# A change to a kernel

A Trainium2 kernel in Tile. Each change is traced through the code before it is run; then its result is given, and at the end why.

## The inputs

The reference program's inputs, by name, type and shape:

~~~text
x: float32 [8, 100, 512]
ctx_1024: float32 [8, 722, 512]
L0_attn_Wi: float32 [512, 512]
L0_attn_bi: float32 [512]
L0_attn_Wg: float32 [512, 512]
L0_attn_bg: float32 [512]
L0_attn_Wo: float32 [512, 512]
L0_attn_bo: float32 [512]
L0_xattn_gamma_media: float32 [512]
L0_xattn_beta_media: float32 [512]
L0_xattn_gamma_lat: float32 [512]
L0_xattn_beta_lat: float32 [512]
L0_xattn_Wq: float32 [512, 1024]
L0_xattn_bq: float32 [1024]
L0_xattn_Wkv: float32 [512, 2048]
L0_xattn_bkv: float32 [2048]
L0_xattn_Wo: float32 [1024, 512]
L0_xattn_bo: float32 [512]
L0_ffn_Wr: float32 [512, 8]
L0_ffn_br: float32 [8]
L0_ffn_W1: float32 [8, 512, 2048]
L0_ffn_W2: float32 [8, 2048, 512]
~~~

## The kernel

This version passes the check below. Parts that the changes do not touch are left out, as marked.

~~~python
from contextlib import ExitStack
import concourse.bass as bass
import concourse.tile as tile
from concourse import mybir
from concourse.masks import make_identity
from concourse._compat import with_exitstack
F32 = mybir.dt.float32
FR = mybir.dt.float32r
F16 = mybir.dt.float16
I32 = mybir.dt.int32
U32 = mybir.dt.uint32
AF = mybir.ActivationFunctionType
ALU = mybir.AluOpType
AX = mybir.AxisListType
PSUM = bass.MemoryType.PSUM
DRAM = bass.MemoryType.DRAM
P = 128
B, TQ, D = 8, 100, 512
NT = B * TQ
KD = D // P
M = 722
S = M + TQ
NKT = 7
H, DH = 8, 128
INNER = H * DH
NE, FF = 8, 2048
EPS = 1e-5
SCALE = DH ** -0.5
ROWS = H * TQ
NMORE = 6
HALF = 384, 416
NTT = 7
MANUAL = {mybir.EngineType.PE, mybir.EngineType.DVE, mybir.EngineType.Activation}
class Kern:
    def __init__(self, ctx, tc, io):
        self.tc, self.nc, self.io = tc, tc.nc, io
        nc = tc.nc
        self.const = ctx.enter_context(tc.tile_pool(name="const", bufs=1))
        self.dram = ctx.enter_context(tc.tile_pool(name="scratch", bufs=1, space=DRAM))
        self.ps = ctx.enter_context(tc.tile_pool(name="ps", bufs=2, space=PSUM))
        self.small = ctx.enter_context(tc.tile_pool(name="small", bufs=4))
        self.ident = self.const.tile([P, P], F32, name="ident")
        make_identity(nc, self.ident)
        self.nw = 0
        self.mhalf = self.const.tile([P, 8], F32, name="mhalf")
        nc.gpsimd.memset(self.mhalf, -0.5)
    def pools(self, st):
        return lambda n, bufs, side="left": st.enter_context(
            self.tc.tile_pool(name=n, bufs=bufs, side=side, reuse_waits="tile"))
    def big(self, name):
        return self.ps.tile([P, 2, 512], F32, tag="big", name=name)
    def acc(self, name):
        return self.ps.tile([P, 512], F32, tag="acc", name=name)
    def tr(self, name):
        return self.ps.tile([P, 4, P], F32, tag="tr", name=name)
    def split(self, hi, lo, src):
        self.nc.scalar.copy(hi, src)
        self.nc.vector.tensor_tensor(lo, src, hi.bitcast(F32), ALU.subtract)
    def mm3(self, out, pairs):
        n = len(pairs)
        for i, ((ah, al), (bh, bl)) in enumerate(pairs):
            self.nc.tensor.matmul(out, al, bh, start=(i == 0), stop=False)
            self.nc.tensor.matmul(out, ah, bl, start=False, stop=False)
            self.nc.tensor.matmul(out, ah, bh, start=False, stop=(i == n - 1))
    def rows_bcast(self, pool, src, n, parts, name):
        t = pool.tile([parts, n], F32, name=name)
        self.nc.sync.dma_start(t, src.rearrange("(o n) -> o n", o=1).to_broadcast([parts, n]))
        return t
    def rstd(self, out, var, n, parts):
        self.nc.vector.tensor_scalar(out, var, EPS, None, ALU.add)
        self.nc.gpsimd.tensor_tensor(out, out, self.mhalf[:parts, :n], ALU.pow)
    def stats(self, mv, src, parts):
        st = self.small.tile([P, 6], F32, tag="st", name="st")
        self.nc.vector.bn_stats(st[:parts], src)
        self.nc.vector.bn_aggr(mv, st[:parts])
    def norm(self, out, src, parts, act=False):
        mv = self.small.tile([P, 2], F32, tag="mv", name="mv")[:parts]
        r = self.small.tile([P, 1], F32, tag="r", name="r")[:parts]
        self.stats(mv, src, parts)
        self.rstd(r, mv[:, 1:2], 1, parts)
        if act:
            self.nc.vector.scalar_tensor_tensor(mv[:, 0:1], mv[:, 0:1], -1.0, r, ALU.mult, ALU.mult)
            self.nc.scalar.activation(out, src, AF.Identity, bias=mv[:, 0:1], scale=r)
        else:
            self.nc.vector.tensor_scalar(out, src, mv[:, 0:1], r, ALU.subtract, ALU.mult)
    def norm_affine(self, out, src, g, b, parts):
        mv = self.small.tile([P, 2], F32, tag="mv", name="mv")[:parts]
        r = self.small.tile([P, 1], F32, tag="r", name="r")[:parts]
        self.stats(mv, src, parts)
        self.rstd(r, mv[:, 1:2], 1, parts)
        self.nc.vector.scalar_tensor_tensor(out, src, mv[:, 0:1], g, ALU.subtract, ALU.mult)
        self.nc.vector.scalar_tensor_tensor(out, out, r, b, ALU.mult, ALU.add)
    def transpose_split(self, hi, lo, src, parts, name):
        t = self.tr(name)
        for k in range(KD):
            self.nc.tensor.transpose(t[:, k, :parts], src[:, k * P:(k + 1) * P], self.ident[:parts, :parts])
        self.split(hi, lo, t[:, :, :parts])
    def weight(self, raws, splits, src, name):
        i = self.nw
        self.nw += 1
        raw = raws[i % len(raws)].tile([P, 4, 512], F32, tag="wraw", name=name + "_raw")
        self.nc.sync.dma_start(raw, src)
        sp = splits[i % len(splits)]
        hi = sp.tile([P, 4, 512], FR, tag="whi", name=name + "_hi")
        lo = sp.tile([P, 4, 512], FR, tag="wlo", name=name + "_lo")
        self.split(hi, lo, raw)
        return hi, lo
    def phase_ab(self, cst):
        nc, tc, io = self.nc, self.tc, self.io
        self.x1d = self.dram.tile([B, TQ, D], F32, name="x1d")
        self.lnd = self.dram.tile([2, B, TQ, D], F32, name="lnd")
        self.lntd = self.dram.tile([2, B, P, KD, TQ], F32, name="lntd")
        self.qpd = [self.dram.tile([P, KD, 4, ROWS], F32, name=f"qpd{i}") for i in range(2)]
        with ExitStack() as st:
            pool = self.pools(st)
            one, t2, wp = pool("ab1", 1), pool("abt", 3), pool("abw", 3)
            a2s, ast = st.enter_context(ExitStack()), st.enter_context(ExitStack())
            a2 = self.pools(a2s)("a2", 2, "right")
            wa = self.pools(ast)("wa", 1, "right")
            def col(src, n, name):
                t = one.tile([P, n], F32, name=name)
                nc.scalar.dma_start(t, src.rearrange("(t p) -> p t", p=P), allow_slow_non_contiguous=True)
                return t
            def piece(w, et, name):
                raw = wp.tile([P, KD, 256], F32, tag="wraw", name=name + "_raw")
                nc.sync.dma_start(raw, io[w][:, et * 256:(et + 1) * 256].rearrange("(k p) e -> p k e", p=P))
                t = [wa.tile([P, KD, 256], FR, name=f"{name}_{i}") for i in range(2)]
                nc.scalar.copy(t[0], raw)
                (nc.gpsimd if name == "wg0" else nc.vector).tensor_tensor(t[1], raw, t[0].bitcast(F32), ALU.subtract)
                return t
            def weight(src, name):
                hi = wp.tile([P, 4, 512], FR, tag="whi", name=name + "_hi")
                lo = wp.tile([P, 4, 512], FR, tag="wlo", name=name + "_lo")
                for i in range(2):
                    raw = wp.tile([P, 2, 512], F32, tag="wraw", name=f"{name}_raw{i}")
                    k = slice(2 * i, 2 * i + 2)
                    nc.sync.dma_start(raw, src[:, k, :])
                    self.split(hi[:, k, :], lo[:, k, :], raw)
                return hi, lo
            xnT = [one.tile([P, KD, NT], FR, tag=f"T{i}", name=f"xnT{i}") for i in range(2)]
            def load_x(p):
                x = a2.tile([TQ, 2, D], F32, tag="x", name=f"x{p}")
                nc.sync.dma_start(x, io["x"][2 * p:2 * p + 2].rearrange("b t d -> t b d"))
                return x
            def norm_x(p, x):
                for j in range(2):
                    b = 2 * p + j
                    xn = a2.tile([TQ, D], F32, tag="xn", name=f"xn{b}")
                    self.norm(xn, x[:, j, :], TQ, act=p > 1)
                    c = slice(b * TQ, (b + 1) * TQ)
                    self.transpose_split(xnT[0][:, :, c], xnT[1][:, :, c], xn, TQ, f"xnp{b}")
            xs = [load_x(0), load_x(1)]
            bg, bi = col(io["bg"], 4, "bg"), col(io["bi"], 4, "bi")
            norm_x(0, xs[0])
            wg = [piece("WgT", 0, "wg0")]
            wi = [piece("WiT", 0, "wi0")]
            norm_x(1, xs[1])
            wg.append(piece("WgT", 1, "wg1"))
            wi.append(piece("WiT", 1, "wi1"))
            xs = [load_x(2), load_x(3)]
            wo = weight(io["WoT"].rearrange("(k p) e -> p k e", p=P), "wo")
            bq = col(io["bq"], H, "bq")
            bo = self.rows_bcast(one, io["bo"], D, TQ, "bo")
            gl = self.rows_bcast(one, io["gl"], D, TQ, "gl")
            bl = self.rows_bcast(one, io["bl"], D, TQ, "bl")
            self.gm = self.rows_bcast(self.const, io["gm"], D, P, "gm")
            self.bm = self.rows_bcast(self.const, io["bm"], D, P, "bm")
            hT = [[t2.tile([P, 2, NT], FR, tag=f"h{i}", name=f"hT{i}_{p}") for i in range(2)] for p in range(2)]
            def gates(hf, et):
                c = slice(hf * 400, hf * 400 + 400)
                e = slice(et % 2 * P, (et % 2 + 1) * P)
                pt = self.big(f"ug{hf}{et}")
                for i, w in ((1, wg[et // 2]), (0, wi[et // 2])):
                    self.mm3(pt[:, i, :400], [((w[0][:, k, e], w[1][:, k, e]), (xnT[0][:, k, c], xnT[1][:, k, c])) for k in range(KD)])
                g = a2.tile([P, 2, 400], F32, tag="g", name=f"g{hf}{et}")
                g, u = g[:, 0, :], g[:, 1, :]
                nc.scalar.activation(g, pt[:, 1, :400], AF.Sigmoid, bias=bg[:, et:et + 1])
                nc.vector.tensor_scalar(u, g, -1.0, 1.0, ALU.mult, ALU.add)
                nc.vector.scalar_tensor_tensor(u, pt[:, 0, :400], bi[:, et:et + 1], u, ALU.add, ALU.mult)
                nc.vector.memset(g.rearrange("p (b t) -> p b t", t=TQ)[:, :, 0:1], 0.0)
                h = a2.tile([P, 400], F32, tag="h", name=f"h{hf}{et}")
                nc.vector.tensor_tensor_scan(h, g, u, 0.0, ALU.mult, ALU.add)
                t = hT[et // 2]
                self.split(t[0][:, et % 2, c], t[1][:, et % 2, c], h)
            lnT = []
            def latents(b):
                if not lnT:
                    lnT.extend(one.tile([P, KD, NT], FR, tag=f"T{i}", name=f"lnT{i}") for i in range(2))
                c = slice(b * TQ, (b + 1) * TQ)
                x = a2.tile([TQ, D], F32, tag="xr", name=f"xr{b}")
                nc.sync.dma_start(x, io["x"][b])
                nc.gpsimd.tensor_tensor(x, x, bo, ALU.add)
                o = self.acc(f"o{b}")
                self.mm3(o[:TQ], [((hT[k // 2][0][:, k % 2, c], hT[k // 2][1][:, k % 2, c]), (wo[0][:, k, :], wo[1][:, k, :])) for k in range(KD)])
                nc.vector.tensor_tensor(x, x, o[:TQ], ALU.add)
                nc.sync.dma_start(self.x1d[b], x)
                y = a2.tile([TQ, D], F32, tag="y", name=f"lat{b}")
                self.norm(y, x, TQ, act=True)
                self.norm_affine(y, y, gl, bl, TQ)
                return y
            def latents2(b, y):
                c = slice(b * TQ, (b + 1) * TQ)
                self.transpose_split(lnT[0][:, :, c], lnT[1][:, :, c], y, TQ, f"lnp{b}")
                t0 = a2.tile([TQ, D], FR, tag="ln0", bufs=1, name=f"ln0_{b}")
                t1 = a2.tile([TQ, D], FR, tag="ln1", bufs=1, name=f"ln1_{b}")
                nc.scalar.copy(t0, y)
                nc.gpsimd.tensor_tensor(t1, y, t0.bitcast(F32), ALU.subtract)
                for i, t in ((0, t0), (1, t1)):
                    nc.sync.dma_start(self.lnd[i, b], t.bitcast(F32))
                    nc.sync.dma_start(self.lntd[i, b], lnT[i][:, :, c].bitcast(F32))
            wqk = {}
            qTs = {}
            def qk_weights(hh):
                cw = slice(hh * 512, hh * 512 + 512)
                wqk[hh] = (weight(io["Wq"][:, cw].rearrange("(k p) e -> p k e", p=P), f"wq{hh}"),
                           weight(io["WkT"][cw, :].rearrange("(h p) d -> p h d", p=P), f"wk{hh}"))
            def q_heads(hp, hf):
                if hf == 0:
                    qTs[hp] = [t2.tile([P, 2, NT], FR, tag=f"h{i}", name=f"qT{i}_{hp}") for i in range(2)]
# ... lines 220 to 229 left out
            def q_keys(hp, hf):
                c = slice(hf * 400, hf * 400 + 400)
                w, q = wqk[hp // 2][1], qTs[hp]
                for dt in range(KD):
                    d = slice(dt * P, (dt + 1) * P)
                    if dt % 2:
                        pt = [self.acc(f"qp{hp}{dt}{hf}{j}") for j in range(2)]
                    else:
                        pt = self.big(f"qp{hp}{dt}{hf}")
                        pt = [pt[:, j, :] for j in range(2)]
                    stg = sp.tile([P, 4, 2, TQ], F32, tag="s", name=f"stg{hp}{dt}{hf}")
                    for j in range(2):
                        h = (2 * hp + j) % 4
                        self.mm3(pt[j][:, :400], [((w[0][:, h, d], w[1][:, h, d]), (q[0][:, j, c], q[1][:, j, c]))])
                    for j in range(2):
                        eng = nc.scalar.copy if j else nc.vector.tensor_copy
                        eng(stg[:, :, j, :], pt[j][:, :400].rearrange("p (b q) -> p b q", q=TQ))
                    nc.sync.dma_start(self.qpd[hf][:, dt, :, hp * 200:(hp + 1) * 200], stg.rearrange("p b j q -> p b (j q)"))
            gates(0, 0)
            gates(0, 1)
            norm_x(2, xs[0])
            gates(0, 2)
            norm_x(3, xs[1])
            gates(0, 3)
            ys = {}
            for b in range(4):
                gates(1, b)
                if b > 1:
                    latents2(b - 2, ys[b - 2])
                ys[b] = latents(b)
            ast.close()
            sp = pool("stg", 5)
            qk_weights(0)
            ys[4] = latents(4)
            latents2(2, ys[2])
            ys[5] = latents(5)
            latents2(3, ys[3])
            q_heads(0, 0)
            ys[6] = latents(6)
            latents2(4, ys[4])
            ys[7] = latents(7)
            q_heads(1, 0)
            latents2(5, ys[5])
            q_keys(0, 0)
            latents2(6, ys[6])
            q_keys(1, 0)
            latents2(7, ys[7])
            a2s.close()
            self.media(cst)
            self.load(0)
            q_heads(0, 1)
            q_heads(1, 1)
# ... lines 282 to 294 left out
            self.prep(0, 5)
            q_heads(3, 1)
            q_keys(3, 0)
            q_keys(3, 1)
    def media(self, cst):
        pool = self.pools(cst)
        self.xta, self.rawp = pool("cxta", 1, "right"), pool("craw", 8, "right")
        self.raws, self.xts = {}, {}
    def load_rows(self, b):
        for kt in range(6):
            n = min(P, M - kt * P)
            self.raws[b, kt] = self.rawp.tile([P, D], F32, tag="raw", name=f"raw{b}_{kt}")
            self.nc.sync.dma_start(self.raws[b, kt][:n], self.io["ctx"][b, kt * P:kt * P + n, :])
    def load_latents(self, b):
        self.xts[b] = [(self.xtb if b % 2 else self.xta).tile([P, KD, S], FR, tag=f"xt{i}", name=f"xt{i}_{b}") for i in range(2)]
        for i in range(2):
            self.nc.sync.dma_start(self.xts[b][i][:, :, M:].bitcast(F32), self.lntd[i, b])
    def load(self, b):
        self.load_latents(b)
        self.load_rows(b)
    def media_norm(self, b, kt):
        n = min(P, M - kt * P)
        x = self.raws[b, kt][:n]
        self.norm_affine(x, x, self.gm[:n], self.bm[:n], n)
    def media_turn(self, b, kt):
        n = min(P, M - kt * P)
        c = slice(kt * P, kt * P + n)
        self.transpose_split(self.xts[b][0][:, :, c], self.xts[b][1][:, :, c], self.raws[b, kt][:n], n, f"xp{b}_{kt}")
    def prep(self, b, kt):
        self.media_norm(b, kt)
        self.media_turn(b, kt)
    def phase_c(self, cst):
        nc, tc, io = self.nc, self.tc, self.io
        self.otd = [self.dram.tile([P, KD, H, n], F32, name=f"otd{i}") for i, n in enumerate(HALF)]
        with ExitStack() as st:
            pool = self.pools(st)
            ap = pool("ca", 3, "right")
            self.xtb, qp, two, xnp, one = pool("cxtb", 1), pool("cq", 2), pool("c2", 2), pool("cxn", 9), pool("c1", 1)
            self.init_slots(one)
            groups = [(0, (128, 128)), (256, (128, 128)), (512, (128, 128, 32))]
            raws, xts, xns = self.raws, self.xts, {}
            def keys(b, kt):
                if kt == 6:
                    n = S - 6 * P
                    t = xnp.tile([P, D], FR, tag="x6", bufs=2, name=f"x6_{b}")
# ... lines 340 to 342 left out
                    xns[b, kt] = t
                    return
                t = [xnp.tile([P, D], FR, tag=f"xn{i}", name=f"xn{i}_{b}_{kt}") for i in range(2)]
                xns[b, kt] = t
# ... lines 347 to 351 left out
            def keys_low(b, kt):
                if kt < 6:
                    n = min(P, M - kt * P)
                    t = xns[b, kt]
                    nc.vector.tensor_tensor(t[1][:n], raws.pop((b, kt))[:n], t[0][:n].bitcast(F32), ALU.subtract)
            def queries(u):
                b, (r0, rows) = u // 3, groups[u % 3]
                n = sum(rows)
                raw = qp.tile([P, KD, 288], F32, tag="qraw", bufs=2, name=f"qraw{u}")
                nc.sync.dma_start(raw[:, :, :n], self.qpd[b // 4][:, :, b % 4, r0:r0 + n])
                t = qp.tile([P, KD, 576], FR, tag="q", name=f"q_{u}")
                nc.scalar.copy(t[:, :, :n], raw[:, :, :n])
                nc.vector.tensor_tensor(t[:, :, 320:], raw[:, :, :256], t[:, :, :256].bitcast(F32), ALU.subtract)
                if n > 256:
                    nc.vector.tensor_tensor(t[:, :, 288:320], raw[:, :, 256:], t[:, :, 256:288].bitcast(F32), ALU.subtract)
                return t
            class Rows:
                def __init__(me, u, j, at):
                    me.u, me.j, me.at, me.n = u, j, at, groups[u % 3][1][j]
                    me.c = slice(j * P, j * P + me.n)
                def products(me):
# ... lines 373 to 386 left out
                    me.a = ap.tile([P, 950], F32, tag="a", name=f"a{u}_{j}")
                    nc.gpsimd.memset(me.a[:n, S:S + P].rearrange("p (i c) -> p i c", i=2)[:, :, :10], 0.0)
                def fold_high(me):
                    n = me.n
                    nc.scalar.copy(me.a[:n, :S], me.s[n:2 * n])
                def fold_low(me):
                    n = me.n
                    nc.vector.tensor_tensor(me.a[:n, :S], me.s[:n], me.a[:n, :S], ALU.add)
                    me.s = me.a[:, :S]
                def max(me):
                    n = me.n
                    me.mx = self.small.tile([P, 1], F32, tag="mx", name="mx")[:n]
                    me.sm = self.small.tile([P, 1], F32, tag="sm", name="sm")[:n]
                    nc.vector.tensor_reduce(me.mx, me.s[:n], AX.X, ALU.max)
                    nc.vector.tensor_scalar(me.mx, me.mx, -SCALE, None, ALU.mult)
                def exp(me):
                    nc.scalar.activation(me.a[:me.n, :S], me.s[:me.n], AF.Exp, bias=me.mx, scale=SCALE, accum_out=me.sm)
                def divide(me):
                    n, a = me.n, me.a
                    nc.vector.reciprocal(me.sm, me.sm)
                    nc.scalar.mul(a[:n, :S], a[:n, :S], me.sm)
                    nc.gpsimd.tensor_copy(a[:n, 832:832 + S - 6 * P], a[:n, 6 * P:S])
                def turn(me):
                    n = me.n
                    me.t = {}
                    for k0, k1 in ((0, 4), (4, 7)) if n == P else ((0, 7),):
                        t = self.tr(f"at{me.u}_{me.j}_{k0}")
                        if n < P:
                            t = t.rearrange("p k n -> p (k n)")[:, :NKT * n].rearrange("p (k n) -> p k n", n=n)
                        for k in range(k0, k1):
                            nc.tensor.transpose(t[:, k - k0, :n], me.a[:n, k * P:(k + 1) * P], self.ident[:n, :n])
                        me.t[k0] = t[:, :k1 - k0, :n]
                def high(me, k0, k1):
                    nc.scalar.copy(me.at[0][:, k0:k1, me.c], me.t[k0])
                def low(me, k0, k1):
                    nc.vector.tensor_tensor(me.at[1][:, k0:k1, me.c], me.t[k0], me.at[0][:, k0:k1, me.c].bitcast(F32), ALU.subtract)
                def put(me, k0, k1):
                    me.high(k0, k1)
                    me.low(k0, k1)
            class Values:
                def __init__(me, u, at):
                    me.u, me.at, me.b, me.n = u, at, u // 3, sum(groups[u % 3][1])
                    me.ot = two.tile([P, KD, 288], F32, tag="ot", name=f"ot{u}")
                    me.o = {}
                def products(me, dt):
                    at, n = me.at, me.n
                    d = slice(dt * P, (dt + 1) * P)
                    o = me.o[dt] = self.acc(f"o{me.u}_{dt}")[:, :n]
                    for kt in range(6):
                        x = xns[me.b, kt]
                        nc.tensor.matmul(o, x[1][:, d], at[0][:, kt, :n], start=(kt == 0), stop=False)
                        nc.tensor.matmul(o, x[0][:, d], at[1][:, kt, :n], start=False, stop=False)
                        nc.tensor.matmul(o, x[0][:, d], at[0][:, kt, :n], start=False, stop=False)
                    x = xns[me.b, 6]
                    nc.tensor.matmul(o, x[:118, d], at[0][:118, 6, :n], start=False, stop=False)
                    nc.tensor.matmul(o, x[:54, d], at[1][:54, 6, :n], start=False, stop=True)
                def copy(me, dt):
                    (nc.scalar.copy if dt % 2 else nc.vector.tensor_copy)(me.ot[:, dt, :me.n], me.o[dt])
                    if dt == KD - 1:
                        me.store()
# ... lines 447 to 470 left out
                def products(me, dt):
                    pass
                copy = products
            class Norms:
                def __init__(me, u):
                    b = u // 3 + 1
                    me.tiles = [(raws[b, kt], min(P, M - kt * P)) for kt in range(u % 3 * 2, u % 3 * 2 + 2)] if b < B else []
                def stats(me):
                    if not me.tiles:
                        return
                    me.mv = self.small.tile([P, 2, 2], F32, tag="mv2", name="mv2")
                    me.r = self.small.tile([P, 2], F32, tag="r2", name="r2")
                    st = self.small.tile([P, 2, 6], F32, tag="st2", name="st2")
                    n = min(n for x, n in me.tiles)
                    for i, (x, n) in enumerate(me.tiles):
                        nc.vector.bn_stats(st[:n, i, :], x[:n])
                    for i, (x, n) in enumerate(me.tiles):
                        nc.vector.bn_aggr(me.mv[:n, i, :], st[:n, i, :])
                    if n == P:
                        self.rstd(me.r, me.mv[:, :, 1], 2, P)
                    else:
                        for i, (x, n) in enumerate(me.tiles):
                            self.rstd(me.r[:n, i:i + 1], me.mv[:n, i, 1:2], 1, n)
                def center(me):
                    for i, (x, n) in enumerate(me.tiles):
                        nc.vector.scalar_tensor_tensor(x[:n], x[:n], me.mv[:n, i, 0:1], self.gm[:n], ALU.subtract, ALU.mult)
                def scale(me):
                    for i, (x, n) in enumerate(me.tiles):
                        nc.vector.scalar_tensor_tensor(x[:n], x[:n], me.r[:n, i:i + 1], self.bm[:n], ALU.mult, ALU.add)
            def turn_media(u, i):
                b = u // 3 + 1
                if b < B:
                    self.media_turn(b, u % 3 * 2 + i)
            def unit(u, v, norm):
# ... lines 505 to 512 left out
                at = [two.tile([P, NKT, 288], FR, tag=f"at{i}", name=f"at{i}_{u}") for i in range(2)]
                r = [Rows(u, j, at) for j in range(len(groups[u % 3][1]))]
                kts = ((0, 1, 2), (3, 4, 5, 6), ())[u % 3]
                for kt in kts:
                    keys(b, kt)
                norm.scale()
                norm = Norms(u + 1)
                r[0].products()
                r[0].max()
# ... lines 522 to 528 left out
                if len(r) == 2:
                    v.products(0)
                    r[0].turn()
                    r[0].high(0, 4)
                    r[1].divide()
# ... lines 534 to 536 left out
                else:
# ... lines 538 to 540 left out
                    v.products(0)
                    r[0].turn()
                    r[2].fold_low()
                    r[2].max()
# ... lines 545 to 551 left out
                if len(r) == 3:
                    r[2].divide()
                norm.stats()
                r[1].turn()
                r[1].put(0, 4)
                r[1].put(4, 7)
                v.copy(1)
                norm.center()
                v.products(2)
                if u + 1 < 3 * B:
                    qs[u + 1] = queries(u + 1)
                if len(r) == 3:
                    r[2].turn()
                    r[2].put(0, 7)
                turn_media(u, 0)
# ... lines 567 to 571 left out
                if len(r) == 3:
                    turn_media(u, 1)
                return at, norm
            qs = {0: queries(0)}
            v = Nothing()
            self.load_rows(1)
            norm = Norms(0)
            norm.stats()
            norm.center()
            with tc.manual_schedule(engines=MANUAL):
                for u in range(3 * B):
                    at, norm = unit(u, v, norm)
                    v = Values(u, at)
                for dt in range(KD):
                    v.products(dt)
                    v.copy(dt)
    def load_consts(self):
        nc, io, c = self.nc, self.io, self.const
        bv = c.tile([P, H], F32, name="bv")
        nc.sync.dma_start(bv, io["bv"].rearrange("(t p) -> p t", p=P), allow_slow_non_contiguous=True)
        wr = c.tile([P, KD, NE], F32, name="wr")
        nc.sync.dma_start(wr, io["Wr"].rearrange("(k p) e -> p k e", p=P), allow_slow_non_contiguous=True)
        self.dense_consts = bv, wr, self.rows_bcast(c, io["box"], D, P, "box"), self.rows_bcast(c, io["br"], NE, P, "br")
    def init_slots(self, one):
        nc = self.nc
        W, NO = D + 4, 6
        self.xsd = self.dram.tile([NE * P, W], F32, name="xsd")
        self.xod = self.dram.tile([NO * P, W], F32, name="xod")
        empty = one.tile([P, W], F32, name="empty")
        nc.gpsimd.memset(empty, 0.0)
        nc.gpsimd.memset(empty[:, D + 1:D + 2].bitcast(U32), 4 * NT)
        self.empty = empty
    def fill_slots(self, i):
        if i < NE:
            self.nc.sync.dma_start(self.xsd[i * P:(i + 1) * P, :], self.empty)
        elif i < NE + 6:
            self.nc.sync.dma_start(self.xod[(i - NE) * P:(i - NE + 1) * P, :], self.empty)
    def phase_de(self):
        nc, tc, io = self.nc, self.tc, self.io
        NO, W = 6, D + 4
        with ExitStack() as st:
            pool = self.pools(st)
            raws, splits = [], []
            for i in range(4):
                if i < 2:
                    raws.append(pool(f"er{i}", 1))
                splits.append(pool(f"es{i}", 1))
            one = pool("e1", 1)
            self.nw = 0
            eo = one.tile([1, NO], I32, name="eo")
            nov = one.tile([1, 1], I32, name="nov")
            xs = one.tile([P, NTT, W], F32, name="xs")
            slot = one.tile([P, NTT], U32, name="slot")
            self.oslot = one.tile([P, NTT], U32, name="oslot")
            wp = (raws, splits)
            more = st.enter_context(ExitStack())
            self.dense(wp, xs, slot, eo, nov, more)
            self.experts(wp, xs, slot, eo, nov)
    def dense(self, wp, xs, slot, eo, nov, more):
        nc, tc, io = self.nc, self.tc, self.io
        W, NO, V = D + 4, 6, nc.vector
        with ExitStack() as st:
            pool = self.pools(st)
            orp, op = self.pools(more)("dor", 4, "right"), self.pools(more)("dop", 2, "right")
            d1, two, small = pool("d1", 1), pool("d2", 2), self.small
            def load(i):
                half, h = i // H, i % H
                n = HALF[half]
                raws[half, h] = orp.tile([P, KD, HALF[1]], F32, tag="oraw", name=f"oraw{half}{h}")[:, :, :n]
                nc.sync.dma_start(raws[half, h], self.otd[half][:, :, h, :])
            def weight(i, src, name):
                raw = wp[0][i % 2].tile([P, 4, 512], F32, tag="wraw", name=name + "_raw")
                nc.sync.dma_start(raw, src)
                hi = wp[1][i].tile([P, 4, 512], FR, tag="whi", name=name + "_hi")
                lo = wp[1][i].tile([P, 4, 512], FR, tag="wlo", name=name + "_lo")
                return raw, hi, lo
            def weight_high(w):
                for i in range(2):
                    k = slice(2 * i, 2 * i + 2)
                    nc.scalar.copy(w[1][:, k], w[0][:, k])
            def weight_low(w, eng):
                for i in range(4):
                    eng.tensor_tensor(w[2][:, i], w[0][:, i], w[1][:, i].bitcast(F32), ALU.subtract)
            raws = {}
            for i in range(4):
                load(i)
            wv = [weight(i, io["Wv"][:, i * 512:(i + 1) * 512].rearrange("(k p) e -> p k e", p=P), f"wv{i}") for i in range(2)]
            wo = [weight(2 + i, io["Wox"][i * 512:(i + 1) * 512, :].rearrange("(h p) d -> p h d", p=P), f"wox{i}") for i in range(2)]
            bv, wr, box, br = self.dense_consts
            iot = d1.tile([P, NE], F32, name="iot")
            nc.gpsimd.iota(iot, [[1, NE]], base=0, channel_multiplier=0, allow_small_or_imprecise_dtypes=True)
            tok = d1.tile([P, NTT], U32, name="tok")
            nc.gpsimd.iota(tok, [[P, NTT]], base=0, channel_multiplier=1)
            nc.gpsimd.tensor_copy(xs[:, :, D + 1].bitcast(U32), tok)
            tri = d1.tile([P, P], F16, name="tri")
            ones = d1.tile([P, P], F16, name="ones")
            nc.gpsimd.memset(ones, 1.0)
            nc.gpsimd.affine_select(tri, ones, [[1, P]], ALU.is_ge, 0.0, base=0, channel_multiplier=-1)
            oh = d1.tile([P, NTT, NE], F16, name="oh")
            cum = d1.tile([P, NTT, NE], F16, name="cum")
            t7 = lambda n, dt=F32: d1.tile([P, NTT], dt, name=n)
            eid, rank = t7("eid"), t7("rank")
            for t in (oh, cum, eid, rank):
                nc.gpsimd.memset(t, 0.0)
            ovs, ots, acc, ox, xrT, ys, lgs, e128 = {}, {}, {}, {}, {}, {}, {}, {}
            rows = lambda t: min(P, NT - t * P)
            def turn_in(half, h):
                n, src = HALF[half], raws.pop((half, h))
                t = ots[half, h] = [op.tile([P, KD, HALF[1]], FR, tag=f"ot{i}", name=f"ots{i}_{half}{h}")[:, :, :n] for i in range(2)]
                nc.scalar.copy(t[0], src)
                for eng, k in ((nc.gpsimd, slice(3, 4)), (V, slice(0, 3))):
                    eng.tensor_tensor(t[1][:, k], src[:, k], t[0][:, k].bitcast(F32), ALU.subtract)
                if half * H + h + 4 < 2 * H:
                    load(half * H + h + 4)
            def values(half, h):
                e = slice(h % 4 * P, (h % 4 + 1) * P)
                w, f = wv[h // 4], ots.pop((half, h))
                a = acc[half, h] = self.acc(f"ov{half}{h}")[:, :HALF[half]]
                self.mm3(a, [((w[1][:, k, e], w[2][:, k, e]), (f[0][:, k, :], f[1][:, k, :])) for k in range(KD)])
            def values_out(half, h):
                hp, j, n = h // 2, h % 2, HALF[half]
                if j == 0:
                    ovs[half, hp] = [two.tile([P, 2, HALF[1]], FR, tag=f"ov{i}", bufs=6, name=f"ov{i}_{half}{hp}")[:, :, :n] for i in range(2)]
                ov, a = ovs[half, hp], acc.pop((half, h))
                nc.scalar.activation(ov[0][:, j, :], a, AF.Identity, bias=bv[:, h:h + 1])
                V.scalar_tensor_tensor(ov[1][:, j, :], a, bv[:, h:h + 1], ov[0][:, j, :].bitcast(F32), ALU.add, ALU.subtract)
            def project(t, between=None):
                half, n = int(t > 2), rows(t)
                ov = [ovs[half, i] for i in range(4)]
                c = slice(t * P - half * HALF[0], t * P - half * HALF[0] + n)
                x = two.tile([P, D], F32, tag="x1", name=f"x1_{t}")
                nc.sync.dma_start(x[:n], self.x1d.rearrange("b t d -> (b t) d")[t * P:t * P + n, :])
                nc.gpsimd.tensor_tensor(x[:n], x[:n], box[:n], ALU.add)
                ps = self.big(f"ox{t}")
                ox[t] = ps, x
                a = ps[:n, 0, :]
                for h in range(H):
                    v, w = ov[h // 2], wo[h // 4]
                    for i, (m, g) in enumerate(((1, 0), (0, 1), (0, 0))):
                        nc.tensor.matmul(a, v[m][:, h % 2, c], w[1 + g][:, h % 4, :], start=(h == i == 0), stop=(h == H - 1 and i == 2))
                    for f in (between or {}).get(h, ()):
                        f()
            def add(t):
                n, (ps, x) = rows(t), ox[t]
                row = xs[:n, t, :]
                V.tensor_tensor(row[:, :D], x[:n], ps[:n, 0, :], ALU.add)
                mv = small.tile([P, 2], F32, tag="mv", name="mv")[:n]
                self.stats(mv, row[:, :D], n)
                self.rstd(row[:, D + 3:], mv[:, 1:2], 1, n)
                y = ys[t] = two.tile([P, D], F32, tag="y", name=f"y{t}")
                V.tensor_scalar(y[:n], row[:, :D], mv[:, 0:1], row[:, D + 3:], ALU.subtract, ALU.mult)
                V.scalar_tensor_tensor(row[:, D + 2:D + 3], mv[:, 0:1], -1.0, row[:, D + 3:], ALU.mult, ALU.mult)
            def turn(t):
                n, y = rows(t), ys.pop(t)
                ps = self.tr(f"xr{t}")
                for k in range(KD):
                    nc.tensor.transpose(ps[:, k, :n], y[:n, k * P:(k + 1) * P], self.ident[:n, :n])
                xrT[t] = two.tile([P, KD, P], F32, tag="xrT", name=f"xrT{t}")
                nc.scalar.copy(xrT[t][:, :, :n], ps[:, :, :n])
            def logits(t):
                n, x = rows(t), xrT.pop(t)
                lgs[t] = ox[t][0][:, 1, :] if t < 3 else self.acc(f"lg{t}")
                lg = lgs[t][:n, :NE]
                for k in range(KD):
                    nc.tensor.matmul(lg, x[:, k, :n], wr[:, k, :], start=(k == 0), stop=(k == KD - 1))
            def choose(t):
                n = rows(t)
                pr = small.tile([P, NE], F32, tag="pr", name="pr")[:n]
                V.tensor_tensor(pr, lgs[t][:n, :NE], br[:n], ALU.add)
                nc.scalar.activation(pr, pr, AF.Sigmoid)
                m8 = small.tile([P, 8], F32, tag="m8", name="m8")[:n]
                i8 = small.tile([P, 8], U32, tag="i8", name="i8")[:n]
                V.max_with_indices(m8, i8, pr)
                V.tensor_copy(eid[:n, t:t + 1], i8[:, 0:1])
                V.tensor_scalar(oh[:n, t, :], iot[:n], eid[:n, t:t + 1], None, ALU.is_equal)
                if t + 1 < NTT:
                    V.tensor_tensor(cum[:n, t + 1, :], cum[:n, t, :], oh[:n, t, :], ALU.add)
                e128[t] = small.tile([P, 1], F32, tag="e128", name="e128")[:n]
                V.tensor_scalar(e128[t], eid[:n, t:t + 1], float(P), None, ALU.mult)
                nc.gpsimd.tensor_copy(xs[:n, t, D:D + 1], m8[:, 0:1])
            def count(t):
                n = rows(t)
                pk = lgs[t][:n, NE:2 * NE]
                nc.tensor.matmul(pk, tri[:n, :n], oh[:n, t, :], start=True, stop=False)
                nc.tensor.matmul(pk, ones[:, :n], cum[:, t, :], start=False, stop=True)
            def place(t):
                n, pk = rows(t), lgs.pop(t)[:rows(t), NE:2 * NE]
                junk = small.tile([P, NE], F32, tag="junk", name="junk")[:n]
                far = small.tile([P, 1], F32, tag="far", name="far")[:n]
                r = rank[:n, t:t + 1]
                V.scalar_tensor_tensor(junk, pk, -1.0, oh[:n, t, :], ALU.add, ALU.mult, accum_out=r)
                V.tensor_scalar(far, r, float(P), 65536.0, ALU.is_ge, ALU.mult)
                V.scalar_tensor_tensor(slot[:n, t:t + 1], far, r, e128.pop(t), ALU.add, ALU.add)
                nc.gpsimd.indirect_dma_start(
                    out=self.xsd[:, :], out_offset=bass.IndirectOffsetOnAxis(ap=slot[:n, t:t + 1], axis=0),
                    in_=xs[:n, t, :], in_offset=None, bounds_check=NE * P - 1, oob_is_err=False)
            def head(half, h):
                values(half, h)
                nh = half * H + h + 2
                if nh < 2 * H:
                    turn_in(nh // H, nh % H)
                values_out(half, h)
            with tc.manual_schedule(engines=MANUAL):
                weight_high(wv[0])
                weight_low(wv[0], V)
                turn_in(0, 0)
                turn_in(0, 1)
                weight_high(wv[1])
                weight_low(wv[1], nc.gpsimd)
                for h in range(H):
                    head(0, h)
                    if h == 2:
                        weight_high(wo[0])
                        weight_low(wo[0], nc.gpsimd)
                    if h == 4:
                        weight_high(wo[1])
                        weight_low(wo[1], V)
                head(1, 0)
                project(0)
                head(1, 1)
                add(0)
                project(1)
                turn(0)
                head(1, 2)
                logits(0)
                add(1)
                choose(0)
                head(1, 3)
                count(0)
                place(0)
                turn(1)
                project(2)
                logits(1)
                choose(1)
                head(1, 4)
                add(2)
                head(1, 5)
                count(1)
                place(1)
                turn(2)
                head(1, 6)
                logits(2)
                choose(2)
                head(1, 7)
                project(3, {4: [lambda: count(2), lambda: place(2)]})
                add(3)
                project(4, {5: [lambda: turn(3)], 7: [lambda: logits(3)]})
                choose(3)
                add(4)
                project(5, {3: [lambda: count(3), lambda: place(3)], 5: [lambda: turn(4)], 7: [lambda: logits(4)]})
                choose(4)
                add(5)
                project(6, {4: [lambda: count(4), lambda: place(4)], 7: [lambda: turn(5), lambda: logits(5)]})
                add(6)
                choose(5)
                count(5)
                place(5)
                turn(6)
                logits(6)
                choose(6)
                count(6)
                place(6)
            more.close()
            wp[0].extend(self.pools(more)(f"er{2 + i}", 1, "right") for i in range(NMORE))
            self.nw = 4
            tot = self.acc("total")[:, :NE]
            nc.tensor.matmul(tot, ones, cum[:, NTT - 1, :], start=True, stop=False)
            nc.tensor.matmul(tot, ones, oh[:, NTT - 1, :], start=False, stop=True)
            sel = d1.tile([P, NTT, NE], F32, name="sel")
            t8 = lambda n, dt=F32: d1.tile([P, NE], dt, name=n)
# ... lines 842 to 849 left out
            c6 = d1.tile([1, NO, NE], F32, name="c6")
            nc.gpsimd.iota(c6, [[1, NO], [0, NE]], base=0, channel_multiplier=0, allow_small_or_imprecise_dtypes=True)
            V.tensor_tensor(c6, inc[0:1].rearrange("p (o e) -> p o e", o=1).to_broadcast([1, NO, NE]), c6, ALU.is_le)
            ef = d1.tile([1, NO], F32, name="ef")
# ... lines 854 to 866 left out
    def experts(self, wp, xs, slot, eo, nov):
        nc, tc, io = self.nc, self.tc, self.io
        W = D + 4
        with ExitStack() as st:
            pool = self.pools(st)
            two, three = pool("x2", 2), pool("x3", 3)
            loaded = {}
            rows = {}
            def fetch(i):
                x = two.tile([P, W], F32, tag="xb", bufs=4, name=f"xb{i}")
                src = self.xsd[i * P:(i + 1) * P, :] if i < NE else self.xod[(i - NE) * P:(i - NE + 1) * P, :]
                nc.sync.dma_start(x, src)
                rows[i] = x
            def begin(i):
                xT = [two.tile([P, KD, P], FR, tag=f"bT{j}", name=f"bT{j}_{i}") for j in range(2)]
                x, y = rows[i], two.tile([P, D], F32, tag="bn", name=f"bn{i}")
                nc.scalar.activation(y, x[:, :D], AF.Identity, bias=x[:, D + 2:D + 3], scale=x[:, D + 3:])
                self.transpose_split(xT[0], xT[1], y, P, f"bx{i}")
                return xT
            def block(i, e, xT, nxt):
                x = rows.pop(i)
                w1 = io["W1"][e] if isinstance(e, int) else io["W1"][bass.ds(e, 1)].rearrange("o d f -> (o d) f")
                w2 = io["W2"][e] if isinstance(e, int) else io["W2"][bass.ds(e, 1)].rearrange("o d f -> (o d) f")
                hT, hs, out = {}, {}, None
                def turn(c):
                    t = [two.tile([P, 4, P], FR, tag=f"hT{c}{j}", bufs=1, name=f"hT{j}_{i}_{c}") for j in range(2)]
                    self.transpose_split(t[0], t[1], hs[c], P, f"hx{i}_{c}")
                    hT[c] = t
                if nxt is not None:
                    fetch(nxt)
                for c in range(4):
# ... lines 898 to 902 left out
                    hs[c] = three.tile([P, 512], F32, tag="h", name=f"h{i}_{c}")
                    nc.scalar.activation(hs[c], a, AF.Gelu)
                    if c:
                        turn(c - 1)
                    if c == 2 and nxt is not None:
                        out = begin(nxt)
                y = self.acc(f"y{i}")
                for c in range(4):
                    w = self.weight(*wp, w2[c * 512:(c + 1) * 512, :].rearrange("(k p) d -> p k d", p=P), f"w2_{i}_{c}")
                    if c == 1:
                        turn(3)
                    for k in range(4):
                        ah, al, bh, bl = hT[c][0][:, k, :], hT[c][1][:, k, :], w[0][:, k, :], w[1][:, k, :]
# ... lines 916 to 919 left out
                nc.gpsimd.indirect_dma_start(
                    out=io["out"][:, :], out_offset=bass.IndirectOffsetOnAxis(ap=x.bitcast(U32)[:, D + 1:D + 2], axis=0),
                    in_=x[:, :D], in_offset=None, bounds_check=NT - 1, oob_is_err=False)
                return out
            sp = [mybir.EngineType.SP]
            expert = lambda j: nc.values_load(eo[0:1, j:j + 1], engines=sp, min_val=0, max_val=NE - 1)
            fetch(0)
            st = begin(0)
            for i in range(NE + 2):
                if i == 1:
                    for t in range(NTT):
                        n = min(P, NT - t * P)
                        nc.gpsimd.indirect_dma_start(
                            out=self.xod[:, :], out_offset=bass.IndirectOffsetOnAxis(ap=self.oslot[:n, t:t + 1], axis=0),
                            in_=xs[:n, t, :], in_offset=None, bounds_check=6 * P - 1, oob_is_err=False)
                st = block(i, i if i < NE else expert(i - NE), st, i + 1 if i < NE + 1 else None)
            more = nc.values_load(nov[0:1, 0:1], min_val=0, max_val=6)
            with tc.If(more > 2):
                for j in range(2, 6):
                    fetch(NE + j)
                    block(NE + j, expert(j), begin(NE + j), None)
@with_exitstack
def kernel_body(ctx: ExitStack, tc: tile.TileContext, io):
    k = Kern(ctx, tc, io)
    with ExitStack() as cst:
        k.phase_ab(cst)
        k.phase_c(cst)
    k.phase_de()
    return k
def kernel(**inputs):
    import numpy as np
# ... lines 951 to 954 left out
    host = {
# ... lines 956 to 958 left out
        "WoT": a["L0_attn_Wo"].T, "bo": a["L0_attn_bo"],
        "gm": a["L0_xattn_gamma_media"], "bm": a["L0_xattn_beta_media"],
        "gl": a["L0_xattn_gamma_lat"], "bl": a["L0_xattn_beta_lat"],
        "Wq": a["L0_xattn_Wq"], "bq": a["L0_xattn_bq"],
# ... lines 963 to 968 left out
    arrays, io = {}, {}
    for name, v in host.items():
        v = np.ascontiguousarray(v)
        arrays["in_" + name] = v
        io[name] = nc.dram_tensor("in_" + name, v.shape, mybir.dt.from_np(v.dtype), kind="ExternalInput").ap()
    io["out"] = nc.dram_tensor("out", (NT, D), F32, kind="ExternalOutput").ap()
# ... lines 975 to 979 left out
~~~

## The check

Each version is built for the chip and then run in the instruction-level simulator with its race detector on. The run must end, and the outputs must be finite and agree with the reference within bounds. A version can fail by a data race, a semaphore race, a deadlock, NaN or inf, wrong values, a read of memory that it has not written, or a refusal by the build. The simulator fills memory that was never written with NaN and refuses most reads of bytes that still belong to an earlier tile. Tile gives a tile its slot at its first write; tiles of one tag take their slots in the order in which the code first writes them, while other ready work may be reordered; a deadlock over slots is found when the kernel is built. The race detector takes semaphore waits and drains, with what follows from them, as order. Queue order serves between TensorE's matmuls and transposes, except in the row-tile case below; on another engine it does not order a compute instruction's write after an earlier compute instruction's read, whatever the distance. It also counts as data races, when nothing orders them, two engines on one PSUM bank and 32-partition quadrant, reads included; two matmuls from different row tiles of one tiling mode into one bank and quadrant; and two Pool instructions in which different Q7 cores both read or both write the same 16 partitions, the cores being counted from each operand's start partition. A wait on an engine's compute instruction covers its earlier compute instructions. Most reads of SBUF or PSUM bytes last written under another tensor's name are refused, padding included.

## Change 1, to the kernel above

~~~diff
--- before.py
+++ after.py
@@ -163,8 +163,6 @@
             bo = self.rows_bcast(one, io["bo"], D, TQ, "bo")
             gl = self.rows_bcast(one, io["gl"], D, TQ, "gl")
             bl = self.rows_bcast(one, io["bl"], D, TQ, "bl")
-            self.gm = self.rows_bcast(self.const, io["gm"], D, P, "gm")
-            self.bm = self.rows_bcast(self.const, io["bm"], D, P, "bm")
             hT = [[t2.tile([P, 2, NT], FR, tag=f"h{i}", name=f"hT{i}_{p}") for i in range(2)] for p in range(2)]
             def gates(hf, et):
                 c = slice(hf * 400, hf * 400 + 400)
@@ -298,7 +296,9 @@
             q_keys(3, 1)
     def media(self, cst):
         pool = self.pools(cst)
-        self.xta, self.rawp = pool("cxta", 1, "right"), pool("craw", 8, "right")
+        self.xta, self.rawp, gb = pool("cxta", 1, "right"), pool("craw", 8, "right"), pool("cgb", 1, "right")
+        self.gm = self.rows_bcast(gb, self.io["gm"], D, P, "gm")
+        self.bm = self.rows_bcast(gb, self.io["bm"], D, P, "bm")
         self.raws, self.xts = {}, {}
     def load_rows(self, b):
         for kt in range(6):
@@ -632,7 +632,7 @@
         W, NO, V = D + 4, 6, nc.vector
         with ExitStack() as st:
             pool = self.pools(st)
-            orp, op = self.pools(more)("dor", 4, "right"), self.pools(more)("dop", 2, "right")
+            orp, op = self.pools(more)("dor", 3, "right"), self.pools(more)("dop", 3, "right")
             d1, two, small = pool("d1", 1), pool("d2", 2), self.small
             def load(i):
                 half, h = i // H, i % H
@@ -653,7 +653,7 @@
                 for i in range(4):
                     eng.tensor_tensor(w[2][:, i], w[0][:, i], w[1][:, i].bitcast(F32), ALU.subtract)
             raws = {}
-            for i in range(4):
+            for i in range(3):
                 load(i)
             wv = [weight(i, io["Wv"][:, i * 512:(i + 1) * 512].rearrange("(k p) e -> p k e", p=P), f"wv{i}") for i in range(2)]
             wo = [weight(2 + i, io["Wox"][i * 512:(i + 1) * 512, :].rearrange("(h p) d -> p h d", p=P), f"wox{i}") for i in range(2)]
@@ -673,7 +673,7 @@
             eid, rank = t7("eid"), t7("rank")
             for t in (oh, cum, eid, rank):
                 nc.gpsimd.memset(t, 0.0)
-            ovs, ots, acc, ox, xrT, ys, lgs, e128 = {}, {}, {}, {}, {}, {}, {}, {}
+            ovs, ots, acc, ox, xrT, mvs, ys, lgs, e128 = {}, {}, {}, {}, {}, {}, {}, {}, {}
             rows = lambda t: min(P, NT - t * P)
             def turn_in(half, h):
                 n, src = HALF[half], raws.pop((half, h))
@@ -681,8 +681,8 @@
                 nc.scalar.copy(t[0], src)
                 for eng, k in ((nc.gpsimd, slice(3, 4)), (V, slice(0, 3))):
                     eng.tensor_tensor(t[1][:, k], src[:, k], t[0][:, k].bitcast(F32), ALU.subtract)
-                if half * H + h + 4 < 2 * H:
-                    load(half * H + h + 4)
+                if half * H + h + 3 < 2 * H:
+                    load(half * H + h + 3)
             def values(half, h):
                 e = slice(h % 4 * P, (h % 4 + 1) * P)
                 w, f = wv[h // 4], ots.pop((half, h))
@@ -718,7 +718,11 @@
                 mv = small.tile([P, 2], F32, tag="mv", name="mv")[:n]
                 self.stats(mv, row[:, :D], n)
                 self.rstd(row[:, D + 3:], mv[:, 1:2], 1, n)
-                y = ys[t] = two.tile([P, D], F32, tag="y", name=f"y{t}")
+                mvs[t] = mv
+            def normal(t):
+                n, mv = rows(t), mvs.pop(t)
+                row = xs[:n, t, :]
+                y = ys[t] = two.tile([P, D], F32, tag="y", bufs=1, name=f"y{t}")
                 V.tensor_scalar(y[:n], row[:, :D], mv[:, 0:1], row[:, D + 3:], ALU.subtract, ALU.mult)
                 V.scalar_tensor_tensor(row[:, D + 2:D + 3], mv[:, 0:1], -1.0, row[:, D + 3:], ALU.mult, ALU.mult)
             def turn(t):
@@ -726,7 +730,7 @@
                 ps = self.tr(f"xr{t}")
                 for k in range(KD):
                     nc.tensor.transpose(ps[:, k, :n], y[:n, k * P:(k + 1) * P], self.ident[:n, :n])
-                xrT[t] = two.tile([P, KD, P], F32, tag="xrT", name=f"xrT{t}")
+                xrT[t] = two.tile([P, KD, P], F32, tag="xrT", bufs=1, name=f"xrT{t}")
                 nc.scalar.copy(xrT[t][:, :, :n], ps[:, :, :n])
             def logits(t):
                 n, x = rows(t), xrT.pop(t)
@@ -765,12 +769,20 @@
                 nc.gpsimd.indirect_dma_start(
                     out=self.xsd[:, :], out_offset=bass.IndirectOffsetOnAxis(ap=slot[:n, t:t + 1], axis=0),
                     in_=xs[:n, t, :], in_offset=None, bounds_check=NE * P - 1, oob_is_err=False)
-            def head(half, h):
+            def head(half, h, between=()):
                 values(half, h)
-                nh = half * H + h + 2
+                for f in between[:1]:
+                    f()
+                nh = half * H + h + 3
                 if nh < 2 * H:
                     turn_in(nh // H, nh % H)
+                for f in between[1:]:
+                    f()
                 values_out(half, h)
+            def norm(t):
+                return [lambda: add(t), lambda: normal(t)]
+            def settle(t):
+                return [lambda: count(t), lambda: place(t)]
             with tc.manual_schedule(engines=MANUAL):
                 weight_high(wv[0])
                 weight_low(wv[0], V)
@@ -778,9 +790,10 @@
                 turn_in(0, 1)
                 weight_high(wv[1])
                 weight_low(wv[1], nc.gpsimd)
+                turn_in(0, 2)
                 for h in range(H):
                     head(0, h)
-                    if h == 2:
+                    if h == 1:
                         weight_high(wo[0])
                         weight_low(wo[0], nc.gpsimd)
                     if h == 4:
@@ -788,45 +801,41 @@
                         weight_low(wo[1], V)
                 head(1, 0)
                 project(0)
-                head(1, 1)
-                add(0)
-                project(1)
-                turn(0)
-                head(1, 2)
-                logits(0)
-                add(1)
+                head(1, 1, norm(0))
+                project(1, {5: [lambda: turn(0)], 7: [lambda: logits(0)]})
                 choose(0)
+                head(1, 2, norm(1))
                 head(1, 3)
-                count(0)
-                place(0)
                 turn(1)
-                project(2)
-                logits(1)
+                project(2, {2: settle(0), 7: [lambda: logits(1)]})
                 choose(1)
-                head(1, 4)
-                add(2)
+                head(1, 4, norm(2))
                 head(1, 5)
+                turn(2)
                 count(1)
                 place(1)
-                turn(2)
                 head(1, 6)
                 logits(2)
                 choose(2)
                 head(1, 7)
-                project(3, {4: [lambda: count(2), lambda: place(2)]})
+                project(3, {5: settle(2)})
                 add(3)
-                project(4, {5: [lambda: turn(3)], 7: [lambda: logits(3)]})
+                normal(3)
+                project(4, {6: [lambda: turn(3)], 7: [lambda: logits(3)]})
                 choose(3)
                 add(4)
-                project(5, {3: [lambda: count(3), lambda: place(3)], 5: [lambda: turn(4)], 7: [lambda: logits(4)]})
+                normal(4)
+                project(5, {4: settle(3), 6: [lambda: turn(4)], 7: [lambda: logits(4)]})
                 choose(4)
                 add(5)
-                project(6, {4: [lambda: count(4), lambda: place(4)], 7: [lambda: turn(5), lambda: logits(5)]})
+                normal(5)
+                project(6, {4: settle(4), 6: [lambda: turn(5)], 7: [lambda: logits(5)]})
                 add(6)
                 choose(5)
+                normal(6)
+                turn(6)
                 count(5)
                 place(5)
-                turn(6)
                 logits(6)
                 choose(6)
                 count(6)
~~~

### Trace

1. Hunks in order.
   - `phase_ab`: the `gm` and `bm` rows no longer live in `const`.
   - `media`: a new right pool `cgb` (bufs 1) holds them, 2048 bytes each.
   - `dense` pools: `dor` 4 to 3 bufs, `dop` 2 to 3 bufs.
   - Preload `range(4)` to `range(3)`; a dict `mvs` is added; `turn_in` loads +3 instead of +4.
   - `add` is split into `add` and `normal`; `y` and `xrT` go to bufs 1.
   - `head` gains `between` and turns in +3; helpers `norm` and `settle` are added.
   - Schedule: an extra `turn_in(0, 2)`, `wo[0]` at h == 1, and the `turn`, `logits`, `count` and `place` calls move, several into `project`. PSUM tags touched in time: `big`, `acc`, `tr`, two slots each.

2. Are `gm` and `bm` written before use, and alive long enough? `media` runs after `a2s.close()` and before any printed `prep`. The `latents` code uses `gl` and `bl`, not these. In `phase_c`, `Norms.center` and `scale` read them. `cst` closes after `phase_c`, and `phase_de` has no reader. The `rows_bcast` DMA writes all 128 partitions under the same names. Pool nesting is also in order: `cxta`, `craw`, `cgb`, then `ca` on the right. This closes.

3. Space in `dense`. One `oraw` is 4·416·4 = 6656 bytes. `dor` loses 6656. `dop` has tags `ot0` and `ot1`, so it gains 13312. `y` and `xrT` lose 2048 each, and `const` loses 4096. The net is -1536. After `more.close()` the six `er` pools stand beside a smaller left side. In the media stage the 4096 bytes only change pool. No growth remains anywhere.

4. `oraw` with three slots. `load(0..2)` fill them. `turn_in(0, 0)` reads raw 0 and then calls `load(3)`, which reuses that slot after its readers. The same holds for each later one; the last load is index 15, from item 12. `ots` with three slots: items 0, 1, 2 are written first, then `head(0, 0)` issues `values(0, 0)` before `turn_in(0, 3)` takes slot 0. In the middle, `head(1, 0)` reads item 8 and then writes item 11. `head(1, 4)` turns in item 15, and `head(1, 5)` turns in nothing. Every release comes ahead of its reuse.

5. `weight_high(wo[0])` at h == 1: its raw shares `er0` with `wv[0]`, whose readers `weight_high(wv[0])` and `weight_low(wv[0], V)` come first in the manual block. Fine.

6. `y` with one slot: `turn(0)` in `project(1)` precedes `normal(1)` in `head(1, 2)`; `turn(1)` precedes `normal(2)`; `turn(2)` precedes `normal(3)`; `turn(3)`, `turn(4)` and `turn(5)`, inside projects 4, 5 and 6, precede `normal(4)`, `normal(5)` and `normal(6)`. `xrT` with one slot: each `logits(t)` comes before `turn(t+1)`, including `logits(1)` at h = 7 of `project(2)` before `turn(2)`. No circle here.

7. `big` has two slots: `self.ps` has bufs=2 and `big` uses `tag="big"`. Who holds them? `ox[t] = ps, x`, and for t < 3 `lgs[t] = ox[t][0][:, 1, :]`. So tiles 0, 1 and 2 are held until `place(t)` reads `pk = lgs[t][:n, NE:2*NE]`. `project(0)` takes one slot and `project(1)` the other. `project(1)` with `turn(0)` at 5 and `logits(0)` at 7 writes the second bank of ox0, which is live, so that part is sound.

8. Is a slot free when `project(2)` first writes? The PE order before it is `project(0)`, `head(1, 1)`, `project(1)` with `logits(0)`, `head(1, 2)`, `head(1, 3)`, `turn(1)`. The old code ran `count(0)` and `place(0)` after `head(1, 3)` and before `project(2)`. The new line is `project(2, {2: settle(0), 7: [lambda: logits(1)]})`.
   - At h = 0, i = 0, the first matmul goes to `self.big("ox2")`, so it needs a slot.
   - ox0 is still to be written by `count(0)` and read by `place(0)`. Both are called only after the three matmuls of h = 2, so nine matmuls of `project(2)` precede them on PE.
   - ox1 is still to be written by `logits(1)` at h = 7 of the same project, and later by `count(1)`.
   Neither slot can be released before the first matmul of ox2.

9. Could the order bend? `count(0)` needs only `oh` and `cum` from `choose(0)`, and a free scheduler might pull it forward. But PE is in `MANUAL`, and the whole sequence sits inside `tc.manual_schedule(engines=MANUAL)`, so PE follows the written order. `count(0)` is a PE matmul, and `place(0)` begins on DVE, also manual, after it. The cycle is: ox2's first matmul waits for the release of ox0; the release waits for `place(0)`; `place(0)` waits for `count(0)`; `count(0)` stands behind ox2's first matmul on PE.

10. Remaining `big` uses. `project(3)` takes ox1's slot after `place(1)`, which is before `head(1, 6)`. `project(4)` needs ox2, freed by `place(2)` at h = 5 of `project(3)`. From t = 3 on, logits use `acc`, so ox3 and ox4 are freed by `add`. Only `project(2)` is circular.

11. `acc` from t = 3: lg3 is first written in `project(4)` at h = 7 and placed in `project(5)` at h = 4; lg4 and lg5 follow likewise. lg6 comes after `place(5)`. At most two live. The `ov` bufs of 6: `head(1, 4)` writes the seventh pair after `project(2)`, the last reader of the first. Both close.

12. Weighing: the space, the `gm` move and the other rotations hold. The `big` cycle in step 8 does not depend on timing, because both slots have later writes behind the blocked instruction on a manually ordered engine. It would be met when the build assigns slots, before any simulation. The forecast is a deadlock over the `big` slots at `project(2)`.

Verdict before the run: it deadlocks (chance of passing: 3 in 100).

### Result

The version deadlocked.

~~~text
DeadlockException: Deadlock detected!
Tile w2_1_0_raw_9221 (needed by I-9222, InstDMACopy from kernel.py::102) is waiting for a slot of tag 'wraw' of pool 'er0' (bufs=1); all of that tag's slots are held by w2_0_0_raw_8992.
Tile w2_1_1_raw_9239 (needed by I-9240, InstDMACopy from kernel.py::102) is waiting for a slot of tag 'wraw' of pool 'er1' (bufs=1); all of that tag's slots are held by w2_0_1_raw_9010.
Tile x1_4_8538 (needed by I-8539, InstDMACopy from kernel.py::703) is waiting for a slot of tag 'x1' of pool 'd2' (bufs=2); all of that tag's slots are held by x1_2_8322, x1_3_8490.
Tile ox2_8325 (needed by I-8326, InstMatmult from kernel.py::711) is waiting for a slot of tag 'big' of pool 'ps' (bufs=2); all of that tag's slots are held by ox0_8154, ox1_8214.
If the tiles on a line above must be live at the same time, raise bufs= for their tag or give some of them another tag.
  line 984, in kernel: with tile.TileContext(nc) as tc:
~~~

## Trying a fix

Step 8 found this fault, and step 9 its cycle. In the message `ox2_8325`, needed by matmul I-8326, waits for tag `big` (bufs=2), held by `ox0_8154` and `ox1_8214`. A repair must put `settle(0)` ahead of `project(2)`; `head(1, 3)` already accepts it through `between`.

~~~diff
--- before.py
+++ after.py
@@ -806,7 +806,7 @@
                 choose(0)
                 head(1, 2, norm(1))
-                head(1, 3)
+                head(1, 3, settle(0))
                 turn(1)
-                project(2, {2: settle(0), 7: [lambda: logits(1)]})
+                project(2, {7: [lambda: logits(1)]})
                 choose(1)
                 head(1, 4, norm(2))
~~~

With `count(0)` and `place(0)` inside `head(1, 3)`, the last reader of ox0 precedes `project(2)` in the written order of the manual block, and `choose(0)` precedes both. At most two `big` tiles are then live. No space total changes. The single `y` and `xrT` slots, three `ots` slots and six `ov` slots still rotate in order. The remaining risk is a fault that the deadlock hid, such as one around the new `cgb` pool, whose neighbours include left-out lines. Chance of passing: 88 in 100.

The patched version passed the check.

The run confirms that `settle(0)` inside `head(1, 3)` ends the slot deadlock; the patched version was not run on a chip. The patch cures the fault for the check and gives up only running `settle(0)` between matmuls of `project(2)`. "A repair must put `settle(0)` ahead of `project(2)`" is too strong: taking `lgs[0]` from `self.acc`, as for t ≥ 3, would let `add(0)` free ox0; no run tested that.

## Why change 1 failed

A slot passes on only after the last access of its tile, through `lgs[t]` as well, and an engine in `MANUAL` cannot bring that access forward past a blocked write. That a tile takes its slot at its first write comes from the check's terms, and that `ox0_8154` and `ox1_8214` still held theirs is in the message; the engine order is read from `tc.manual_schedule(engines=MANUAL)`, and both runs fit it. Before the change, `count(0)` and `place(0)` stood after `head(1, 3)` and ahead of `project(2)`; the change puts them behind the first nine matmuls of `project(2)`.

On a chip. The build stops while the instructions are being ordered, so no program exists and nothing reaches a chip.

The trace in hindsight. The forecast was right. Steps 7 to 9 decided it. Two details are off: step 9 has `count(0)` need `cum` from `choose(0)`, but it reads `cum[:, 0, :]`, which the memset wrote, while `choose(0)` writes `cum[:n, 1, :]`; and the `pk` line that step 7 quotes for `place(t)` stands in `count(t)`, `place(t)` reading the same columns through `lgs.pop(t)`. The "likewise" of step 11 does not fit lg5 either: `place(5)` comes after `project(6)`, not inside a project, but still before `logits(6)`. Recounted: the nine matmuls of step 8 hold (h = 0 to 2, three each). The space change is -6656 + 13312 - 2048 - 2048 - 4096 = -1536 bytes. The last load, item 15, comes from item 12, and the seventh `ov` pair starts in `head(1, 4)`, after `project(2)`. The patched version keeps the new `cgb` pool, the three-slot rotations and the single `y` and `xrT` slots, and its pass agrees with steps 2 to 6, 10 and 11. No deciding step used left-out lines.

To carry over. When calls are moved behind a tile's first write on a manually ordered engine, as here into the middle of a matmul group, check whether they hold the last write or read of a tile whose slot that first write needs, counting tiles kept alive through an alias such as `lgs[t]`.
